# A change to a kernel

A Trainium2 kernel in Tile for eight cores. Each change is traced through the code before it is run; then its result is given, and at the end why.

## The inputs

From the reference program:

~~~python
kernel_name = 'mk_adaln_d1_jaxref_r8_3ce4e8'
_drawn_inputs = setup_float32
def setup_float32(seed: int=0):
    np.random.seed(seed)
    _w = jnp.asarray
    def _L0_attn_setup():
        import jax, jax.numpy as jnp
        import numpy as np
        B, S, D = (4, 256, 128)
        H = 16
        HD = D // H
        key = jax.random.key(0)
        ks = jax.random.split(key, 5)
        x = jax.random.normal(ks[0], (B, S, D), dtype=jnp.float32)
        w_qkv = jax.random.normal(ks[1], (3 * D, D), dtype=jnp.float32) * (1.0 / np.sqrt(D))
        b_qkv = jax.random.normal(ks[2], (3 * D,), dtype=jnp.float32) * 0.01
        w_out = jax.random.normal(ks[3], (D, D), dtype=jnp.float32) * (1.0 / np.sqrt(D))
        b_out = jax.random.normal(ks[4], (D,), dtype=jnp.float32) * 0.01
        return {'x': x, 'w_qkv': w_qkv, 'b_qkv': b_qkv, 'w_out': w_out, 'b_out': b_out}
    _L0_attn_in = _L0_attn_setup()
    def _L0_ffn_setup():
        import jax, jax.numpy as jnp
        import numpy as np
        import math
        DMODEL = 128
        DFF = 512
        NUM_EXPERTS = 8
        TOPK = 2
        CAP_FACTOR = 1.25
        EPS = 1.1920929e-07
        def _trunc_normal(key, shape, fan_in, scale=1.0):
            std = scale * (1.0 / fan_in) ** 0.5
            return jax.random.truncated_normal(key, -2.0, 2.0, shape, jnp.float32) * std
        key = jax.random.key(0)
        ks = jax.random.split(key, 5)
        return {'x': jax.random.normal(ks[0], (2, 256, DMODEL), jnp.float32), 'router_weight': _trunc_normal(ks[1], (NUM_EXPERTS, DMODEL), DMODEL), 'ff_pre_act_weight': _trunc_normal(ks[2], (NUM_EXPERTS, DFF, DMODEL), DMODEL), 'gate_weight': _trunc_normal(ks[3], (NUM_EXPERTS, DFF, DMODEL), DMODEL), 'ff_post_act_weight': _trunc_normal(ks[4], (NUM_EXPERTS, DMODEL, DFF), DFF)}
    _L0_ffn_in = _L0_ffn_setup()
    _L0_c = _w((lambda *s: np.random.randn(*s).astype(np.float32) * 0.05)(4, 128))
    _L0_wmod = _w((lambda *s: np.random.randn(*s).astype(np.float32) * 0.05)(128, 6 * 128) * 128 ** (-0.5))
    _d = {'L0_attn_x': _L0_attn_in['x'], 'L0_attn_w_qkv': _L0_attn_in['w_qkv'], 'L0_attn_b_qkv': _L0_attn_in['b_qkv'], 'L0_attn_w_out': _L0_attn_in['w_out'], 'L0_attn_b_out': _L0_attn_in['b_out'], 'L0_ffn_router_weight': _L0_ffn_in['router_weight'], 'L0_ffn_ff_pre_act_weight': _L0_ffn_in['ff_pre_act_weight'], 'L0_ffn_gate_weight': _L0_ffn_in['gate_weight'], 'L0_ffn_ff_post_act_weight': _L0_ffn_in['ff_post_act_weight'], 'L0_c': _L0_c, 'L0_wmod': _L0_wmod}
    _x0 = _d['L0_attn_x']
    _d['L0_attn_x'] = jax.random.normal(jax.random.fold_in(jax.random.key(0), 1), (4, 1024, 128), dtype=_x0.dtype)
    del _x0
    return _d
def setup_float32(seed=0):
    import zlib
    import numpy as np
    out = dict(_drawn_inputs(seed))
    spreads = {}
    factors = {'L0_attn_b_qkv': 8.0, 'L0_attn_b_out': 8.0}
    for name, (base, spread) in spreads.items():
        noise = np.random.default_rng([zlib.crc32(name.encode()), seed]).standard_normal(out[name].shape)
        drawn = base * np.exp(spread * noise) if base else spread * noise
        out[name] = jnp.asarray(drawn.astype(out[name].dtype))
    for name, factor in factors.items():
        out[name] = (out[name] * factor).astype(out[name].dtype)
    return out
def setup_inputs():
    return {k: jnp.asarray(v).astype(jnp.bfloat16) for k, v in setup_float32(0).items()}
~~~

## The kernel

This version passes the check below. Lines that stand in the diff are not repeated here, as marked.

~~~python
import contextlib
import numpy as np
import ml_dtypes
import concourse.bass as bass
import concourse.tile as tile
from concourse import mybir
from concourse.kernels.custom_comms.mesh import tile_mesh_allgather_device
F32 = mybir.dt.float32
BF = mybir.dt.bfloat16
ALU = mybir.AluOpType
ACTF = mybir.ActivationFunctionType
AX = mybir.AxisListType
GROUPS = [list(range(8))]
ALLC = ("core_a", "core_b", "hbm")
NEG = -1.0e30
CAP = 64
def input_shard_spec():
    return {
        "L0_attn_x": (("core_a", "core_b"), None, None),
        "L0_c": (("core_a", "core_b"), None),
        "L0_ffn_ff_pre_act_weight": (ALLC, None, None),
        "L0_ffn_gate_weight": (ALLC, None, None),
        "L0_ffn_ff_post_act_weight": (ALLC, None, None),
    }
def _consts():
    ident = np.eye(128, dtype=np.float32)
    tri = np.triu(np.ones((128, 128), np.float32), 1)
    iota = np.tile(np.arange(1, CAP + 1, dtype=np.float32)[None, :], (128, 1))
    ones = np.ones((128, 128), np.float32)
    hm = np.zeros((128, 16), np.float32)
    for h in range(16):
        hm[8 * h : 8 * h + 8, h] = 1.0
    shared = np.concatenate([ident, hm, tri, iota, ones], axis=1)
    per = []
    for p in (0, 1):
        k = np.arange(128)[:, None]
        q = np.arange(64)[None, :]
        m = np.where(k < 64, (k <= q), p == 1).astype(np.float32)
        perm = np.roll(np.eye(128, dtype=np.float32), 64 * p, axis=1)
        per.append(np.concatenate([perm, m, m], axis=1))
    return (
        shared.astype(ml_dtypes.bfloat16),
        np.stack(per).astype(ml_dtypes.bfloat16),
    )
def kernel(tc, ins, outs):
    nc = tc.nc
    x_d = ins["L0_attn_x"]
    wqkv_d, bqkv_d = ins["L0_attn_w_qkv"], ins["L0_attn_b_qkv"]
    wo_d, bo_d = ins["L0_attn_w_out"], ins["L0_attn_b_out"]
    rw_d = ins["L0_ffn_router_weight"]
    wpre_d, wgate_d, wpost_d = (
        ins["L0_ffn_ff_pre_act_weight"],
        ins["L0_ffn_gate_weight"],
        ins["L0_ffn_ff_post_act_weight"],
    )
    c_d, wmod_d = ins["L0_c"], ins["L0_wmod"]
    out_d = outs[0]
    shared_np, per_np = _consts()
    cs_d = nc.inline_tensor(shared_np, name="cshared")
    cm_d = nc.inline_tensor(per_np, name="cper")
    with (
        contextlib.ExitStack() as stack,
# ... lines 63 to 69 stand in the diff
    ):
        dum = cp.tile([128, 1], F32, name="dum")
        half = cp.tile([128, 1], F32, name="half")
        xt = cp.tile([128, 8, 128], BF, name="xt")
        xn = x_d[0].rearrange("(j t) d -> t j d", t=128)
        cc_ = cp.tile([128, 1], BF, name="ccol")
        wmod = cp.tile([128, 768], BF, name="wmod")
        cs0 = cp.tile([128, 144], BF, name="cs0")
        cs1 = cp.tile([128, 320], BF, name="cs1")
        ident, hm16 = cs0[:, 0:128], cs0[:, 128:144]
        tri, iota1, ones = cs1[:, 0:128], cs1[:, 128:192], cs1[:, 192:320]
        wq_n = cp.tile([128, 3, 128], BF, name="wq_n")
        bq = cp.tile([128, 4], BF, name="bq")
        cper = cp.tile([128, 256], BF, name="cper")
        perm, mk128 = cper[:, 0:128], cper[:, 128:256]
        we_n = cp.tile([128, 3, 512], BF, name="we_n")
        xv2 = x_d[0].rearrange("(m s h i) d -> s h i m d", s=2, h=2, i=64)
        xo = cp.tile([128, 4, 128], BF, name="xo")
        wo_n = cp.tile([128, 128], BF, name="wo_n")
        rw_n = cp.tile([8, 128], BF, name="rw_n")
        V = cp.tile([128, 8, 16, 9], BF, name="V")
        mine = [cp.tile([128, 128], BF, name=f"mine{i}") for i in range(4)]
        every = [cp.tile([128, 8, 128], BF, name=f"every{i}") for i in range(4)]
        wmine = cp.tile([128, 1536], BF, name="wmine")
        wall = cp.tile([128, 8, 1536], BF, name="wall")
        mhalf = half[:]
        cc = stack.enter_context(tc.collective(replica_groups=GROUPS, shared_outs=[wall[:]] + [t[:] for t in every], sems=5))
        wsem, *osem = cc.sems
        ET = mybir.EngineType
        sched = stack.enter_context(contextlib.ExitStack())
        sched.enter_context(tc.manual_schedule(engines={ET.PE, ET.Activation, ET.DVE, ET.Pool, ET.SP}))
        nc.sync.dma_start(out=xt[:, 0:2], in_=xn[:, 0:2])
        nc.vector.memset(dum[:], 0.0)
        nc.vector.memset(half[:], -0.5)
        nc.scalar.activation(dum[:], dum[:], ACTF.Exp)
        nc.scalar.dma_start(out=cc_[:], in_=c_d.rearrange("a p -> p a"))
        nc.sync.dma_start(out=wmod[:], in_=wmod_d[:, :])
        nc.scalar.dma_start(out=cs0[:], in_=cs_d[:, 0:144])
        nc.scalar.dma_start(out=wq_n[:], in_=wqkv_d.rearrange("(k o) d -> o k d", k=3))
        nc.gpsimd.dma_start(out=bq[:, 0:3], in_=bqkv_d.rearrange("(k o) -> o k", k=3))
        par = nc.sync.partition_id() % 2
        nc.sync.dma_start(out=cper[:], in_=cm_d[bass.ds(par, 1)].squeeze(0))
        nc.scalar.dma_start(out=xt[:, 2:4], in_=xn[:, 2:4])
        nc.sync.dma_start(out=xt[:, 4:8], in_=xn[:, 4:8])
        nc.sync.dma_start(out=cs1[:], in_=cs_d[:, 144:464])
        nc.sync.dma_start(
            out=we_n[:, 0].rearrange("p (c d) -> p c d", c=4),
            in_=wgate_d[0].rearrange("(c f) d -> f c d", c=4),
        )
        nc.sync.dma_start(
            out=we_n[:, 1].rearrange("p (c d) -> p c d", c=4),
            in_=wpre_d[0].rearrange("(c f) d -> f c d", c=4),
        )
        nc.sync.dma_start(out=we_n[:, 2], in_=wpost_d[0])
        nc.sync.dma_start(out=wo_n[:], in_=wo_d[:, :])
        nc.sync.dma_start(out=rw_n[:], in_=rw_d[:, :])
        nc.sync.dma_start(out=bq[:, 3:4], in_=bo_d.rearrange("(o k) -> o k", k=1))
        nc.sync.dma_start(out=xo[0:64], in_=xv2[1][bass.ds(par, 1)].squeeze(0))
        nc.sync.dma_start(out=xo[64:128], in_=xv2[0][bass.ds(par, 1)].squeeze(0))
        st = cp.tile([128, 8, 6], F32, name="st1")
        mv = cp.tile([128, 8, 2], F32, name="mv1")
        rstd = cp.tile([128, 8], F32, name="rstd1")
        ve = cp.tile([128, 8], F32, name="ve1")
        xh = cp.tile([128, 8, 128], BF, name="xh")
        hT = cp.tile([128, 8, 128], BF, name="hT")
        QT = cp.tile([128, 512], BF, name="QT")
        KT = cp.tile([128, 1024], BF, name="KT")
        Qb = cp.tile([128, 4, 16, 128], BF, name="Qb")
        wT = cp.tile([128, 3, 128], BF, name="wT")
        mod = cp.tile([128, 8], F32, name="mod")
        oc = cp.tile([128, 2], F32, name="oc")
        qb = cp.tile([128, 2], F32, name="qb")
        gg = cp.tile([128, 2], F32, name="gg")
        hm = cp.tile([128, 16, 128], BF, name="hm_x")
        def gg_chain():
            sgn = sp.tile([128, 2], F32, name="sgn")
            gv = mod[:, 2:6:3]
            nc.vector.tensor_scalar(sgn[:], gv, 0.0, 2.0, ALU.is_ge, ALU.mult)
            nc.vector.tensor_scalar(sgn[:], sgn[:], -1.0, None, ALU.add)
            nc.vector.tensor_tensor(gg[:], gv, sgn[:], ALU.mult)
            nc.vector.scalar_tensor_tensor(gg[:], gg[:], 0.25, sgn[:], ALU.max, ALU.mult)
# ... lines 151 to 156 stand in the diff
        def ln_xh(a, b):
            for j in range(a, b):
                nc.vector.tensor_scalar(xh[:, j], xt[:, j], mv[:, j, 0:1], rstd[:, j : j + 1], ALU.subtract, ALU.mult)
        def perm_mm(tp, a, b):
            for j in range(a, b):
                nc.tensor.matmul(tp[:, (j - a) * 128 : (j - a + 1) * 128], lhsT=xh[:, j], rhs=perm, start=True, stop=True, skip_group_check=True)
        def q_mm(ps, i):
            nc.tensor.matmul(ps[:, 0:64], lhsT=wT[:, 0], rhs=hT[:, 2 * i + 1, 0:64], start=True, stop=True, skip_group_check=True)
            nc.tensor.matmul(ps[:, 64:128], lhsT=wT[:, 0], rhs=hT[:, 2 * i, 0:64], start=True, stop=True, skip_group_check=True)
        def qb_mul(eng, i, a, b):
            eng.tensor_tensor(Qb[:, i, a:b], QT[:, i * 128 : (i + 1) * 128].unsqueeze(1).to_broadcast([128, b - a, 128]), hm[:, a:b], ALU.mult)
        def v_evac(eng, ps, a, b):
            o, n = V[:, a:b, :, 0:8], ps.rearrange("p (j h e) -> p j h e", j=b - a, h=16)
            if eng is nc.scalar:
                eng.activation(o, n, ACTF.Copy)
            else:
                eng.tensor_copy(o, n)
        th = sp.tile([128, 1], F32, name="cth")
        nc.scalar.activation(th[:], cc_[:], ACTF.Tanh, scale=0.5)
        ln_stats(0, 2)
        th2 = sp.tile([128, 1], F32, name="cth2")
        nc.vector.tensor_scalar(th2[:], th[:], 0.5, 0.5, ALU.mult, ALU.add)
        sc = sp.tile([128, 1], BF, name="csil")
        nc.vector.tensor_tensor(sc[:], th2[:], cc_[:], ALU.mult)
        modp = psM.tile([128, 512], F32, name="m", tag="m")
        tpw = psS.tile([128, 2048], BF, name="tpw", tag="S")
        for k in range(6):
            nc.tensor.matmul(modp[:, k : k + 1], lhsT=wmod[:, k * 128 : (k + 1) * 128], rhs=sc[:], start=(k == 0), stop=True, skip_group_check=True)
        for k in range(3):
            nc.tensor.transpose(tpw[:, k * 128 : (k + 1) * 128], wq_n[:, k, :], ident)
        nc.scalar.activation(hm[:, 0:8], hm16[:, 0:8].unsqueeze(2).to_broadcast([128, 8, 128]), ACTF.Copy)
# ... lines 188 to 209 stand in the diff
            nc.tensor.matmul(ps0[:, 512 + j * 128 : 640 + j * 128], lhsT=hT[:, j], rhs=wT[:, 2], start=True, stop=True, skip_group_check=True)
# ... lines 211 to 216 stand in the diff
        ln_xh(2, 4)
# ... lines 218 to 238 stand in the diff
            yield 1, False, False
            ps2 = psS.tile([128, 1024], F32, name="psk", tag="S")
            for t, i in enumerate(tiles):
                q_mm(ps2[:, t * 128 : t * 128 + 128], i)
# ... lines 243 to 264 stand in the diff
            dg = cp.tile([128, 128], BF, name="dg")
            nc.vector.tensor_scalar(dg[:], ident, gg[:, 1:2], None, ALU.mult)
            bog = sp.tile([128, 2], F32, name="bog")
            nc.vector.tensor_tensor(bog[:, 0:1], bq[:, 3:4], gg[:, 0:1], ALU.mult)
            yield 1, True, False
# ... lines 270 to 291 stand in the diff
            yield 1, False, False
        ov = out_d.rearrange("b (m s h i) d -> s m i h b d", s=2, h=2, i=64)
        cnt = {"d": 0, "z": 0}
        mk = mk128.unsqueeze(1).to_broadcast([128, 2, 128])
        def tile_units(i):
# ... lines 297 to 303 stand in the diff
                        for s in range(2):
                            h = hh * 4 + bk * 2 + s
                            pieces.append((bk, s * 256, h, 0, 0, 128))
                            pieces.append((bk, s * 256 + 128, h, 1, 0, 64))
                    vw = lambda t: t[:].rearrange("p b (s c) -> p b s c", s=2)[:, :, :, 0:192]
                    ms = []
                    for bk in range(2):
                        ms.append((nc.vector, lambda t, bk=bk: t[:, bk].rearrange("p (s c) -> p s c", s=2)[:, :, 64:192], mk))
                    out.append((i, pieces, pt, vw, ms))
                return out
            if i == 1:
                segs = [([0, 1, 2, 3], 0, True)]
            elif i == 2:
                segs = [([0, 1, 2], 0, False), ([3, 4, 5], 128, True)]
            else:
                segs = [([0, 1, 2, 3], 0, False), ([4, 5, 6, 7], 0, True)]
            for hp in range(8):
                for js, off, dg_ in segs:
                    pieces = []
                    for bk in range(2):
                        h = hp * 2 + bk
                        col = off
                        for j in js:
                            w = 64 if j == 2 * i + 1 else 128
# ... lines 328 to 334 stand in the diff
                        pt = None
                        ms = []
                    vw = lambda t, off=off, col=col: t[:, :, off:col]
                    out.append((i, pieces, pt, vw, ms))
            return out
        def emit_qk(u):
            i, pieces = u[0], u[1]
            S = psS.tile([128, 2, 512], F32, name="Sc", tag="S")
            for (bk, col, h, j, qo, w) in pieces:
                nc.tensor.matmul(
                    S[:, bk, col : col + w],
                    lhsT=KT[:, j * 128 : (j + 1) * 128],
                    rhs=Qb[:, i, h, qo : qo + w],
                    start=True, stop=True, skip_group_check=True,
                )
            return S
        def emit_exp(u, S):
            pt = u[2]
            if pt is None:
                pt = ppool.tile([128, 2, 512], BF, name="Pf")
            nc.scalar.activation(u[3](pt), u[3](S), ACTF.Exp)
            for (eng, sl, m_) in u[4]:
                eng.tensor_tensor(sl(pt), sl(pt), m_, ALU.mult)
            return pt
        def emit_pv(u, pt, y, first):
            for (bk, col, h, j, qo, w) in u[1]:
                nc.tensor.matmul(
                    y[:, h, :], lhsT=pt[:, bk, col : col + 128], rhs=V[:, j, h, :],
# ... lines 363 to 431 stand in the diff
            yield 1, False, False
            acts = []
            gps = {}
            PT = wp.tile([128, 4, 128], BF, name="PT")
            def gp_mm(k):
                gp = gps[k] = psS.tile([128, 2, 512], F32, name="gp", tag="S")
                for m in range(2):
                    for e in range(2):
                        for c in range(4):
                            o = (c * 2 + e) * CAP
                            nc.tensor.matmul(
                                gp[:, m, o : o + CAP],
                                lhsT=wall[:, 2 * k + e, m * 512 + c * 128 : m * 512 + (c + 1) * 128],
                                rhs=hG[:, 2 * k + e], start=True, stop=True, skip_group_check=True,
                            )
# ... lines 447 to 477 stand in the diff
                        nc.tensor.matmul(
                            pe[64 * e : 64 * e + 64, k], lhsT=acts[k][:, c, e],
# ... lines 480 to 493 stand in the diff
            cc.wait_inc(osem[i], 16, acquire=[every[i][:]], expected_ns=3000)
            ev = every[i][:].rearrange("p (b h) d -> p b h d", h=2)
            for s in range(2):
                for hh in range(2):
                    eng = nc.scalar if hh and i == 3 else nc.sync
                    eng.dma_start(out=ov[s, i, :, hh], in_=ev[64 * (1 - s) : 64 * (1 - s) + 64, :, hh])
            yield 1, False, False
        lanes = []
        clock = [0]
        mlock = [None]
        def run_lanes(final=False):
            for ln in list(lanes):
                while ln in lanes and (final or ln["t"] <= clock[0]):
                    if ln["m"] and mlock[0] not in (None, ln["g"]):
                        break
                    try:
                        gap, need, hold_m = next(ln["g"])
                        if hold_m:
                            mlock[0] = ln["g"]
                        elif mlock[0] is ln["g"]:
                            mlock[0] = None
                        ln["t"], ln["m"] = clock[0] + gap, need
                    except StopIteration:
                        lanes.remove(ln)
# ... lines 518 to 556 stand in the diff
        sched.close()
~~~

## The check

Each version is built for the chip and then run in the instruction-level simulator with its race detector on. The run must end, and the outputs must be finite and agree with the reference within bounds. A version can fail by a data race, a semaphore race, a deadlock, NaN or inf, wrong values, a read of memory that it has not written, or a refusal by the build. The simulator fills memory that was never written with NaN and refuses most reads of bytes that still belong to an earlier tile. Tile gives a tile its slot at its first write; tiles of one tag take their slots in the order in which the code first writes them, while other ready work may be reordered; a deadlock over slots is found when the kernel is built. The race detector takes semaphore waits and drains, with what follows from them, as order. Queue order serves between TensorE's matmuls and transposes, except in the row-tile case below; on another engine it does not order a compute instruction's write after an earlier compute instruction's read, whatever the distance. It also counts as data races, when nothing orders them, two engines on one PSUM bank and 32-partition quadrant, reads included; two matmuls from different row tiles of one tiling mode into one bank and quadrant; and two Pool instructions in which different Q7 cores both read or both write the same 16 partitions, the cores being counted from each operand's start partition. A wait on an engine's compute instruction covers its earlier compute instructions. Most reads of SBUF or PSUM bytes last written under another tensor's name are refused, padding included.

## Change 1, to the kernel above

~~~diff
--- before.py
+++ after.py
@@ -63,7 +63,7 @@
         tc.tile_pool(name="const", bufs=1) as cp,
         tc.tile_pool(name="work", bufs=2) as wp,
         tc.tile_pool(name="small", bufs=3) as sp,
-        tc.tile_pool(name="pp", bufs=3) as ppool,
+        tc.tile_pool(name="pp", bufs=4) as ppool,
         tc.tile_pool(name="psS", bufs=3, space=bass.MemoryType.PSUM) as psS,
         tc.tile_pool(name="psY", bufs=1, space=bass.MemoryType.PSUM) as psY,
         tc.tile_pool(name="psM", bufs=1, space=bass.MemoryType.PSUM) as psM,
@@ -151,6 +151,7 @@
         def ln_stats(a, b):
             for j in range(a, b):
                 nc.vector.bn_stats(st[:, j], xt[:, j])
+            for j in range(a, b):
                 nc.vector.bn_aggr(mv[:, j], st[:, j])
             nc.vector.tensor_scalar(ve[:, a:b], mv[:, a:b, 1], 1e-5, None, ALU.add)
             nc.gpsimd.tensor_tensor(rstd[:, a:b], ve[:, a:b], mhalf.to_broadcast([128, b - a]), ALU.pow)
@@ -188,22 +189,22 @@
         nc.scalar.activation(mod[:, 0:6], modp[:, 0:6], ACTF.Copy)
         ln_xh(0, 2)
         nc.vector.tensor_scalar(oc[:], mod[:, 1:5:3], 1.0, None, ALU.add)
+        nc.gpsimd.tensor_scalar(qb[:, 0:1], bq[:, 0:1], 8.0 ** -0.5, None, ALU.mult)
+        nc.gpsimd.tensor_copy(qb[:, 1:2], bq[:, 1:2])
         ln_stats(2, 4)
         gg_chain()
         nc.scalar.activation(wT[:].rearrange("p a b -> p (a b)"), tpw[:, 0:384], ACTF.Copy)
-        nc.gpsimd.tensor_scalar(qb[:, 0:1], bq[:, 0:1], 8.0 ** -0.5, None, ALU.mult)
-        nc.gpsimd.tensor_copy(qb[:, 1:2], bq[:, 1:2])
-        Pd = [cp.tile([128, 2, 512], BF, name=f"Pd{n}") for n in range(3)]
-        P0 = [cp.tile([128, 2, 512], BF, name=f"P0{n}") for n in range(2)]
+        Pd = [cp.tile([128, 2, 512], BF, name=f"Pd{n}") for n in range(4)]
+        P0 = [cp.tile([128, 2, 512], BF, name=f"P0{n}") for n in range(3)]
         for t in P0:
             nc.gpsimd.memset(t[:, :, 192:256], 0.0)
             nc.gpsimd.memset(t[:, :, 448:512], 0.0)
         nc.gpsimd.memset(V[:, :, :, 8:9], 1.0)
         ps0 = psS.tile([128, 1024], F32, name="ps0", tag="S")
         ps1 = psS.tile([128, 1024], F32, name="ps1", tag="S")
-        nc.scalar.activation(hm[:, 8:16], hm16[:, 8:16].unsqueeze(2).to_broadcast([128, 8, 128]), ACTF.Copy)
         perm_mm(ps0, 0, 2)
         nc.scalar.activation(hT[:, 0:2].rearrange("p a b -> p (a b)"), ps0[:, 0:256], ACTF.Identity, bias=mod[:, 0:1], scale=oc[:, 0:1])
+        nc.scalar.activation(hm[:, 8:12], hm16[:, 8:12].unsqueeze(2).to_broadcast([128, 4, 128]), ACTF.Copy)
         q_mm(ps1[:, 0:128], 0)
         nc.tensor.matmul(ps1[:, 512:768], lhsT=wT[:, 1], rhs=hT[:, 0:2].rearrange("p a b -> p (a b)"), start=True, stop=True, skip_group_check=True)
         for j in range(2):
@@ -211,6 +212,7 @@
         nc.scalar.activation(QT[:, 0:128], ps1[:, 0:128], ACTF.Identity, bias=qb[:, 0:1], scale=8.0 ** -0.5)
         nc.vector.tensor_scalar(KT[:, 0:256], ps1[:, 512:768], qb[:, 1:2], None, ALU.add)
         qb_mul(nc.vector, 0, 0, 4)
+        nc.scalar.activation(hm[:, 12:16], hm16[:, 12:16].unsqueeze(2).to_broadcast([128, 4, 128]), ACTF.Copy)
         v_evac(nc.scalar, ps0[:, 512:768], 0, 2)
         for z in range(1, 4):
             qb_mul(nc.vector, 0, 4 * z, 4 * z + 4)
@@ -218,21 +220,19 @@
         for t in Pd:
             nc.gpsimd.memset(t[:, :, 448:512], 0.0)
         ln_stats(4, 8)
-        sched.close()
-        sched.enter_context(tc.manual_schedule(engines={ET.PE, ET.Activation, ET.Pool}))
         woT = cp.tile([128, 136], BF, name="woT")
         rwT = woT[:, 128:136]
         dgs = cp.tile([128, 128], BF, name="dgs")
         gbb = cp.tile([128, 128], F32, name="gbb")
-        def prep(a, b, tiles, dve_hT, qeng):
+        def prep(a, b, tiles, late):
             n = b - a
-            if dve_hT:
+            if late:
                 ln_xh(a, b)
-                yield 1, False, False
             ps = psS.tile([128, 1024], F32, name="psx", tag="S")
             perm_mm(ps, a, b)
             o = hT[:, a:b].rearrange("p a b -> p (a b)")
-            if dve_hT:
+            if late:
+                yield 1, False, False
                 nc.vector.tensor_scalar(o, ps[:, 0 : n * 128], oc[:, 0:1], mod[:, 0:1], ALU.mult, ALU.add)
             else:
                 nc.scalar.activation(o, ps[:, 0 : n * 128], ACTF.Identity, bias=mod[:, 0:1], scale=oc[:, 0:1])
@@ -243,22 +243,22 @@
             nc.tensor.matmul(ps2[:, 512 : 512 + n * 128], lhsT=wT[:, 1], rhs=o, start=True, stop=True, skip_group_check=True)
             for j in range(a, b):
                 nc.tensor.matmul(ps[:, 512 + (j - a) * 128 : 640 + (j - a) * 128], lhsT=hT[:, j], rhs=wT[:, 2], start=True, stop=True, skip_group_check=True)
+            yield 1, False, False
             q0 = tiles[0] * 128
+            nc.scalar.activation(QT[:, q0 : q0 + len(tiles) * 128], ps2[:, 0 : len(tiles) * 128], ACTF.Identity, bias=qb[:, 0:1], scale=8.0 ** -0.5)
             nc.vector.tensor_scalar(KT[:, a * 128 : b * 128], ps2[:, 512 : 512 + n * 128], qb[:, 1:2], None, ALU.add)
-            yield 1, False, False
-            nc.scalar.activation(QT[:, q0 : q0 + len(tiles) * 128], ps2[:, 0 : len(tiles) * 128], ACTF.Identity, bias=qb[:, 0:1], scale=8.0 ** -0.5)
-            if qeng is nc.vector:
-                for z in range(4):
-                    qb_mul(qeng, tiles[0], 4 * z, 4 * z + 4)
-            else:
-                add(pool_qb(tiles), 0)
             v_evac(nc.vector, ps[:, 512 : 512 + n * 128], a, b)
-            yield 1, False, False
+            if late:
+                add(pool_qb([3]), 4)
+            for z in range(4):
+                if z % 2 == 0:
+                    yield 1 if late else 0, False, False
+                qb_mul(nc.vector, tiles[0], 4 * z, 4 * z + 4)
         def pool_qb(tiles):
             for i in tiles:
                 for z in range(4):
                     qb_mul(nc.gpsimd, i, 4 * z, 4 * z + 4)
-                    yield 1 if i == 2 else 2, False, False
+                    yield 2, False, False
         def misc_setup():
             wo_s = cp.tile([128, 128], BF, name="wo_s")
             nc.vector.tensor_scalar(wo_s[:], wo_n[:], gg[:, 0:1], None, ALU.mult)
@@ -270,22 +270,24 @@
             tp = psM.tile([128, 1024], BF, name="m", tag="m")
             nc.tensor.transpose(tp[:, 0:128], wo_s[:], ident)
             nc.tensor.transpose(tp[:, 128:136], rw_n[:], ident[0:8, 0:8])
+            yield 1, False, True
             nc.vector.tensor_copy(woT[:], tp[:, 0:136])
-            yield 1, True, False
             bcp = psM.tile([128, 512], F32, name="m", tag="m")
             nc.tensor.matmul(bcp[:, 0:128], lhsT=ones, rhs=dg[:], start=True, stop=True, skip_group_check=True)
             nc.tensor.matmul(bcp[:, 128:129], lhsT=woT[:, 0:128], rhs=bq[:, 2:3], start=True, stop=True, skip_group_check=True)
+            yield 1, False, True
             nc.vector.tensor_tensor(bog[:, 1:2], bog[:, 0:1], bcp[:, 128:129], ALU.add)
             nc.vector.tensor_scalar(dgs[:], ident, bog[:, 1:2], None, ALU.mult)
             nc.vector.tensor_copy(gbb[:], bcp[:, 0:128])
             yield 1, False, False
         def weights():
             for m in range(3):
+                yield 0, True, False
                 tp = psM.tile([128, 1024], BF, name="m", tag="m")
                 for c in range(4):
                     nc.tensor.transpose(tp[:, c * 128 : (c + 1) * 128], we_n[:, m, c * 128 : (c + 1) * 128], ident)
+                yield 1, False, True
                 nc.vector.tensor_copy(wmine[:, m * 512 : (m + 1) * 512], tp[:, 0:512])
-                yield 1, True, False
             yield 1, False, False
             cc.remote_dma_broadcast_einops(wall[:], wmine[:], remote_sem=wsem, repeat="R p f -> S p R f")
             cc.wait_inc(wsem, 16, acquire=[wall[:]], expected_ns=9000)
@@ -297,7 +299,7 @@
             out = []
             if i == 0:
                 for hh in range(4):
-                    pt = P0[cnt["z"] % 2]
+                    pt = P0[cnt["z"] % 3]
                     cnt["z"] += 1
                     pieces = []
                     for bk in range(2):
@@ -328,7 +330,7 @@
                             pieces.append((bk, col, h, j, 0, w))
                             col += w
                     if dg_:
-                        pt = Pd[cnt["d"] % 3]
+                        pt = Pd[cnt["d"] % 4]
                         cnt["d"] += 1
                         ms = [(nc.vector, lambda t: t[:, :, 320:448], mk)]
                     else:
@@ -363,69 +365,69 @@
                     start=first, stop=True, skip_group_check=True,
                 )
                 first = False
-        def norm(y):
+        def post(i, y):
             rD = sp.tile([128, 16], F32, name="rD")
             nc.vector.reciprocal(rD[:], y[:, :, 8])
             yn = wp.tile([128, 16, 8], BF, name="yn")
             nc.vector.tensor_tensor(yn[:], y[:, :, 0:8], rD[:].unsqueeze(2).to_broadcast([128, 16, 8]), ALU.mult)
-            return yn
-        def post(i, yn):
+            yield 0, True, False
             tp = psM.tile([128, 1024], BF, name="m", tag="m")
             nc.tensor.transpose(tp[:, 0:128], yn[:].rearrange("p a b -> p (a b)"), ident)
+            yield 1, False, True
             yT = wp.tile([128, 128], BF, name="yT")
             nc.vector.tensor_copy(yT[:], tp[:, 0:128])
-            yield 1, True, False
             po = psM.tile([128, 512], F32, name="m", tag="m")
             nc.tensor.matmul(po[:, 0:128], lhsT=ones, rhs=dgs[:], start=True, stop=False)
             nc.tensor.matmul(po[:, 0:128], lhsT=yT[:], rhs=woT[:, 0:128], start=False, stop=True)
+            yield 1, False, True
             x1 = wp.tile([128, 128], F32, name="x1")
             nc.vector.tensor_tensor(x1[:], xo[:, i], po[:, 0:128], ALU.add)
             st2 = sp.tile([128, 6], F32, name="st2")
             nc.vector.bn_stats(st2[:], x1[:])
             mv2 = sp.tile([128, 2], F32, name="mv2")
             nc.vector.bn_aggr(mv2[:], st2[:])
-            rs = sp.tile([128, 1], F32, name="rs2")
             ve2 = sp.tile([128, 1], F32, name="ve2")
             nc.vector.tensor_scalar(ve2[:], mv2[:, 1:2], 1e-5, None, ALU.add)
+            rs = sp.tile([128, 1], F32, name="rs2")
             nc.gpsimd.tensor_tensor(rs[:], ve2[:], mhalf, ALU.pow)
-            yield 3, True, False
+            yield 1, True, False
             xh2 = wp.tile([128, 128], BF, name="xh2")
             nc.vector.tensor_scalar(xh2[:], x1[:], mv2[:, 0:1], rs[:], ALU.subtract, ALU.mult)
             tp = psM.tile([128, 1024], BF, name="m", tag="m")
             nc.tensor.transpose(tp[:, 0:128], xh2[:], ident)
-            yield 1, True, False
+            yield 1, False, True
             h2T = wp.tile([128, 128], BF, name="h2T")
             nc.vector.tensor_scalar(h2T[:], tp[:, 0:128], oc[:, 1:2], mod[:, 3:4], ALU.mult, ALU.add)
             pl = psM.tile([128, 512], F32, name="m", tag="m")
             nc.tensor.matmul(pl[:, 0:8], lhsT=h2T[:], rhs=rwT, start=True, stop=True)
-            lg = sp.tile([128, 8], F32, name="lg")
-            nc.vector.tensor_copy(lg[:], pl[:, 0:8])
+            yield 1, False, True
             m8 = sp.tile([128, 8], F32, name="m8")
-            nc.vector.max(m8[:], lg[:])
+            nc.vector.max(m8[:], pl[:, 0:8])
             M = sp.tile([128, 8], BF, name="M")
-            nc.vector.tensor_scalar(M[:], lg[:], m8[:, 1:2], None, ALU.is_ge)
+            nc.vector.tensor_scalar(M[:], pl[:, 0:8], m8[:, 1:2], None, ALU.is_ge)
             nh = sp.tile([128, 1], F32, name="nh")
             nc.vector.tensor_scalar(nh[:], m8[:, 1:2], -0.5, None, ALU.mult)
-            yield 1, True, False
+            E1 = sp.tile([128, 8], F32, name="E1")
+            nc.vector.tensor_scalar(E1[:], pl[:, 0:8], m8[:, 0:1], None, ALU.is_equal)
             pp = psM.tile([128, 512], F32, name="m", tag="m")
             nc.tensor.matmul(pp[:, 0:8], lhsT=tri, rhs=M[:], start=True, stop=True)
+            yield 1, False, True
             T = sp.tile([128, 1], F32, name="T")
             nc.scalar.activation(T[:], m8[:, 0:1], ACTF.Tanh, bias=nh[:], scale=0.5)
             pm = sp.tile([128, 8], BF, name="pm")
             nc.vector.scalar_tensor_tensor(pm[:], pp[:, 0:8], 1.0, M[:], ALU.add, ALU.mult)
             P = wp.tile([128, 8, CAP], BF, name="P")
             nc.vector.tensor_tensor(P[:], pm[:].unsqueeze(2).to_broadcast([128, 8, CAP]), iota1.unsqueeze(1).to_broadcast([128, 8, CAP]), ALU.is_equal)
+            pg = psM.tile([128, 512], F32, name="m", tag="m")
+            nc.tensor.matmul(pg[:], lhsT=xh2[:], rhs=P[:].rearrange("p a b -> p (a b)"), start=True, stop=True)
             w2 = sp.tile([128, 1], F32, name="w2")
             nc.vector.tensor_scalar(w2[:], T[:], -0.5, 0.5, ALU.mult, ALU.add)
             A = sp.tile([128, 8], F32, name="A")
-            nc.vector.tensor_scalar(A[:], lg[:], m8[:, 0:1], T[:], ALU.is_equal, ALU.mult)
+            nc.vector.tensor_scalar(A[:], E1[:], T[:], w2[:], ALU.mult, ALU.add)
             W = sp.tile([128, 8], BF, name="W")
-            nc.vector.scalar_tensor_tensor(W[:], A[:], w2[:], M[:], ALU.add, ALU.mult)
+            nc.vector.tensor_tensor(W[:], A[:], M[:], ALU.mult)
             Pw = wp.tile([128, 8, CAP], BF, name="Pw")
             nc.gpsimd.tensor_tensor(Pw[:], P[:], W[:].unsqueeze(2).to_broadcast([128, 8, CAP]), ALU.mult)
-            yield 1, True, False
-            pg = psM.tile([128, 512], F32, name="m", tag="m")
-            nc.tensor.matmul(pg[:], lhsT=xh2[:], rhs=P[:].rearrange("p a b -> p (a b)"), start=True, stop=True)
             yield 1, False, True
             hG = wp.tile([128, 8, CAP], BF, name="hG")
             nc.scalar.activation(hG[:].rearrange("p a b -> p (a b)"), pg[:], ACTF.Identity, bias=mod[:, 3:4], scale=oc[:, 1:2])
@@ -447,31 +449,32 @@
             def silu(k):
                 gp = gps[k]
                 t = wp.tile([128, 512], BF, name="tanh")
+                a = wp.tile([128, 4, 2, CAP], BF, name=f"a{k}")
+                acts.append(a)
                 if i == 3:
                     nc.scalar.activation(t[:], gp[:, 0], ACTF.Silu)
-                    a = wp.tile([128, 4, 2, CAP], BF, name=f"a{k}")
                     nc.vector.tensor_tensor(a[:].rearrange("p a b c -> p (a b c)"), gp[:, 1], t[:], ALU.mult)
-                    acts.append(a)
                     return
                 nc.scalar.activation(t[:], gp[:, 0], ACTF.Tanh, scale=0.5)
                 u = wp.tile([128, 512], BF, name="u")
                 nc.vector.scalar_tensor_tensor(u[:], t[:], 1.0, gp[:, 0], ALU.add, ALU.mult)
-                a = wp.tile([128, 4, 2, CAP], BF, name=f"a{k}")
                 nc.vector.scalar_tensor_tensor(a[:].rearrange("p a b c -> p (a b c)"), gp[:, 1], 0.5, u[:], ALU.mult, ALU.mult)
-                acts.append(a)
             gp_mm(0)
             yield 1, True, False
+            silu(0)
             tp = psM.tile([128, 1024], BF, name="m", tag="m")
             for kk in range(4):
                 nc.tensor.transpose(tp[:, kk * 128 : (kk + 1) * 128], Pw[:, 2 * kk : 2 * kk + 2].rearrange("p a b -> p (a b)"), ident)
+            gp_mm(1)
+            yield 1, False, True
             nc.vector.tensor_copy(PT[:].rearrange("p a b -> p (a b)"), tp[:, 0:512])
-            for k in range(4):
+            for k in range(1, 4):
                 silu(k)
                 if k < 3:
                     gp_mm(k + 1)
-                    yield 1, False, False
-            yield 1, True, False
-            pe = psM.tile([128, 4, 128], F32, name="m", tag="m")
+                yield 1, False, False
+            fin = psS.tile([128, 2, 512], F32, name="fin", tag="S")
+            pe = fin[:, 0].rearrange("p (a b) -> p a b", a=4)
             for k in range(4):
                 for e in range(2):
                     for c in range(4):
@@ -480,14 +483,14 @@
                             rhs=wall[:, 2 * k + e, 1024 + c * 128 : 1024 + (c + 1) * 128],
                             start=(k == 0 and c == 0), stop=(c == 3), skip_group_check=True,
                         )
+            yield 1, False, False
             eo = wp.tile([128, 4, 128], BF, name="eo")
-            nc.scalar.activation(eo[:], pe[:], ACTF.Copy)
-            yield 1, True, False
-            pf = psM.tile([128, 512], F32, name="m", tag="m")
+            nc.scalar.activation(eo[:], pe, ACTF.Copy)
             for k in range(4):
-                nc.tensor.matmul(pf[:, 0:128], lhsT=PT[:, k], rhs=eo[:, k], start=(k == 0), stop=(k == 3))
+                nc.tensor.matmul(fin[:, 1, 0:128], lhsT=PT[:, k], rhs=eo[:, k], start=(k == 0), stop=(k == 3))
+            yield 1, False, False
             fg = wp.tile([128, 128], F32, name="fg")
-            nc.vector.tensor_tensor(fg[:], pf[:, 0:128], gbb[:], ALU.mult)
+            nc.vector.tensor_tensor(fg[:], fin[:, 1, 0:128], gbb[:], ALU.mult)
             nc.vector.tensor_tensor(mine[i][:], x1[:], fg[:], ALU.add)
             yield 1, False, False
             cc.remote_dma_broadcast_einops(every[i][:], mine[i][:], remote_sem=osem[i], repeat="R p f -> S p R f")
@@ -518,39 +521,46 @@
                         if mlock[0] is ln["g"]:
                             mlock[0] = None
         def add(g, delay=0):
-            lanes.append({"g": g, "t": clock[0] + delay, "m": True})
+            lanes.append({"g": g, "t": clock[0] + delay, "m": False})
         def drain(g):
             while any(ln["g"] is g for ln in lanes):
                 run_lanes()
                 clock[0] += 1
-        preps = {1: prep(2, 4, [1], False, nc.vector), 2: prep(4, 8, [2, 3], True, nc.gpsimd)}
+        preps = {1: prep(2, 4, [1], False), 2: prep(4, 8, [2, 3], True)}
         add(preps[1])
-        add(weights(), 1)
-        add(misc_setup(), 2)
+        add(weights())
+        add(misc_setup(), 4)
         add(preps[2], 3)
         units = [u for i in range(4) for u in tile_units(i)]
-        y, prev = None, -1
+        N = len(units)
         S = emit_qk(units[0])
+        y = None
+        pts = {}
+        def pv(n):
+            nonlocal y
+            i = units[n][0]
+            first = n == 0 or units[n - 1][0] != i
+            if first:
+                y = psY.tile([128, 16, 9], F32, name="y")
+            emit_pv(units[n], pts.pop(n), y, first)
+            if n + 1 == N or units[n + 1][0] != i:
+                add(post(i, y))
         for n, u in enumerate(units):
-            i = u[0]
-            if n + 1 < len(units):
+            if n + 1 < N:
                 ni = units[n + 1][0]
-                if ni != i and ni in preps:
+                if ni != u[0] and ni in preps:
                     drain(preps[ni])
                 Sn = emit_qk(units[n + 1])
-            pt = emit_exp(u, S)
-            first = i != prev
-            if first and y is not None:
-                add(post(prev, norm(y)), 1)
-            prev = i
             run_lanes()
             clock[0] += 1
-            if first:
-                y = psY.tile([128, 16, 9], F32, name="y")
-            emit_pv(u, pt, y, first)
+            pts[n] = emit_exp(u, S)
+            if n:
+                pv(n - 1)
             S = Sn
+        run_lanes()
+        clock[0] += 1
         nc.scalar.activation(dum[:], dum[:], ACTF.Silu)
-        add(post(3, norm(y)))
+        pv(N - 1)
         while lanes:
             run_lanes()
             clock[0] += 1
~~~

### Trace

1. Hunks in order.
 - `pp` goes from 3 to 4 slots.
 - `ln_stats` splits its loop into all `bn_stats`, then all `bn_aggr`.
 - The preamble moves the two `qb` writes earlier. `Pd` grows from 3 to 4, `P0` from 2 to 3. `hm[:, 8:16]` is written in two halves.
 - The reopening of `sched` goes, so DVE and SP keep code order to the end.
 - `prep` gets new segments. `pool_qb` covers tile 3 only.
 - `misc_setup`, `weights` and `post` hold the `m` slot across yields. `lg` goes and `E1` comes. `pe` and `pf` become the two halves of `fin`, tag `S`.
 - `add` starts lanes with `"m": False`.
 - The main loop runs lanes before `emit_exp` and delays `pv` by one unit.

2. Space. Growth is one `Pf`, one `Pd` and one `P0`, each 2 x 512 x 2 = 2048 bytes per partition. The largest tiles are `wall` at 24576, `Qb` at 16384, and `Pd` at 8192. Everything printed stays far below the roughly 208 KiB usable. In PSUM, `S` is 3 x 4096 bytes = 6 banks, plus one each for `y` and `m`, 8 in all. `fin`, [128, 2, 512] F32, is 4096 bytes and fits its tag.

3. New `P0` and `Pd` members: are their padding columns written? `for t in P0` sets 192:256 and 448:512, and `for t in Pd` sets 448:512, over the whole lists. In a `P0` unit the w=64 piece at col 128 is read as 128:256; exp fills up to 192 and the memset fills the rest. In a `Pd` unit the last piece ends at 448 (i=1: 3*128+64; i=2: 128+3*128-64) and is read to 512. The modulos `% 3` and `% 4` match the lists.

4. `hm`. `qb_mul(nc.vector, 0, 4*z, ...)` with z=2 reads hm 8:12 and z=3 reads 12:16. Both ACT writes stand above them. `qb` reads `bq[:, 0:2]`, loaded by the Pool DMA at the top, and stands before its first use in QT. `bn_aggr` j reads `st[:, j]`, written by the first loop.

5. Is the single `m` slot ever first written before the previous tile's last read in code? `weights`: `yield 0, True, False`, then transposes, `yield 1, False, True`, copy, and only then release. `misc_setup`: tp is held, `woT` copies it, bcp is written in the same segment, held, read, and released. `post`: tp, po, then `yield 1, True, False` after x1; tp, pl, pp, pg are held in a chain, each read before its successor's first write. `hG` reads pg before the lock is dropped. The Pw transposes follow `yield 1, True, False`, and PT is copied before the lock goes. Each lock is taken only by a segment entered with need set, or by its owner. No cycle here.

6. The `y` slot. Unit 3 ends tile 0: `pv(3)` runs in iteration 4 and adds `post(0, y)` with t=5. Iteration 5 calls `run_lanes` before `pv(4)` writes the new y. Could the lock hold `post` back? `"m": False` lets its first segment (`reciprocal`, `yn`) run even while `misc_setup` holds `m`. Both reads of y therefore precede the new write. The same holds at units 11 and 27.

7. The `S` slots. `emit_exp` now follows `run_lanes`, so S_n and S_(n+1) are both live when a lane runs. Does `prep`, with psx and psk, need a fourth slot?
 - n=0: S_0, S_1, psx fill three.
 - n=1: S_1, S_2, psx are live and psk is wanted. PE stops at `q_mm(ps2...)` until exp(1) frees S_1. That segment puts nothing on ACT or DVE, because `yield 1, False, False` now stands before the QT activation. ACT holds only hT, exp(0), exp(1), so exp(1) runs and PE moves on.
 - n=2: S_3 waits with S_2, psx, psk live. ACT does QT and DVE does KT and `v_evac`, none needing S_3. Those release psx and psk.
 - n=5, prep 2: the same, with exp(5) freeing S_5. `late` takes hT on DVE a segment earlier. exp(5) needs `Pd[1]`, unused so far.
 The suspected deadlock closes on that moved yield.

8. Lanes through the middle. prep 2 issues ps at clock 3, hT at 4, psk at 5, KT at 6, `qb_mul` at 7 and 8. `pool_qb([3])` starts at 10 and its last piece is at 16, before unit 28 is emitted at n=27. So `Qb[:, 3]` is written in time, as is `Qb[:, 2]`, needed at n=11. `drain` finds both preps finished.

9. `gp` and `fin`. post(0) takes `m` at 7 and issues gp 0 at 15. post(1) holds `m` from 14 to 16, so post(0) waits until 17 with gp 0 live: S_17, gp 0, S_18 are three. In that segment `silu(0)` reads gp 0 before `gp_mm(1)` asks for a slot; its ACT read precedes exp(17) in ACT order. fin comes about 21 and is read about 22 and 23. At 23 gp 0 of post(1) is a fourth tile, freed by `fg` or exp(23), neither of which needs it. No cycle.

10. `fin` in detail. pe occupies bank 0 with `start=(k == 0 and c == 0)` per 64-partition half, so each half clears its own quadrants. Later k meet clear bits and overwrite, as the Trainium skill's PSUM page describes. pf sits in bank 1 columns 0:128 with its own start at k=0. `eo` on ACT reads bank 0 while nothing writes it, and pf needs `eo`.

11. Routing values. Old: W = ((lg==max)*T + w2)*M. New: E1 = (pl==max), A = E1*T + w2, W = A*M. These are equal. T and w2 are F32 [128,1], the shared dtype that two pointer scalars require. `max` and the comparisons take a single PSUM input on VectorE, which is legal; Pool receives only SBUF operands (`Pw`, `rs`). All pl readers precede pp.

12. Work-tile slots. x1 lives from 9 to 23 for post(0), 16 to 30 for post(1), and from about 31 for post(2); two slots suffice. hG, P and Pw of consecutive posts overlap by at most two. Pf is read one unit after it is written, with four slots.

13. SP and DVE in code order. Each core broadcasts `mine[i]` before `cc.wait_inc(osem[i], ...)`, in the same order on all cores, so code order on SP creates no cross-core wait ahead of its own send. The engine on which `wait_inc` sits is not printed; the printed order is sound for any of them.

14. Tail. `run_lanes`, then `pv(N - 1)` with `pts[43]` set at n=43, then post(3) drains. `nonlocal y` binds the kernel's `y`. `norm` and `qeng` have no remaining users.

15. Weighing. No fault was found. The riskiest access is psk written as a fourth `S` tile while exp(n) is still ahead; the yield before the QT activation lets exp(n) free the slot. A pass is forecast.

Verdict before the run: it passes the check (chance of passing: 82 in 100).

### Result

The version passed the check.

## Why change 1 passed

A near version deadlocked:

~~~text
concourse.bass_interp.DeadlockException: Deadlock detected!
Tile y_455 (needed by I-456, InstMatmult from kernel.py::362) is waiting for a slot of tag 'y' (without tag= or offset=, a tile's tag is its name) of pool 'psY' (bufs=1); all of that tag's slots are held by y_331.
If the tiles on a line above must be live at the same time, raise bufs= for their tag or give some of them another tag.
Core 0, ins I-457, InstMatmult from kernel.py::362 deadlocked waiting for instruction I-456, InstMatmult from kernel.py::362 to start in instruction I-457
[cut]
~~~

From that version to this one:

~~~diff
--- before.py
+++ after.py
@@ -283,4 +283,5 @@
         def weights():
             for m in range(3):
+                yield 0, True, False
                 tp = psM.tile([128, 1024], BF, name="m", tag="m")
                 for c in range(4):
@@ -521,5 +522,5 @@
                             mlock[0] = None
         def add(g, delay=0):
-            lanes.append({"g": g, "t": clock[0] + delay, "m": True})
+            lanes.append({"g": g, "t": clock[0] + delay, "m": False})
         def drain(g):
             while any(ln["g"] is g for ln in lanes):
~~~

The case turns on a rule in the message: tag `y` of `psY` has one slot, so tile 0's `y` must be read out before tile 1's can be written.

`pv(3)` in iteration 4 adds `post(0, y)` at clock 5. `misc_setup`, added with delay 4 and earlier in `lanes`, takes `mlock` at clock 5 and frees it at 7. Iteration 5 calls `run_lanes()`, then `pv(4)` writes the new y.

With `"m": False`, the first segment of `post`, `reciprocal` and the `yn` multiply, still runs at 5. It uses no `m` tile; `yield 0, True, False` asks for the lock afterwards.

The near version's `"m": True` makes `if ln["m"] and mlock[0] not in (None, ln["g"])` hold that segment until 7. The readers of the old y then follow the matmul into the new one. On DVE they stand behind `bog`'s read of `bcp`, whose matmul on PE is behind that blocked matmul. The message shows `y_455` waiting on `y_331` and I-457 behind I-456 on PE; the DVE side of the cycle is read from the code. Tile found it in the build, so nothing reached a chip.

The trace in hindsight. The forecast was right. Step 6 decided it: it asked whether the lock could hold `post` back and closed on `"m": False` with `misc_setup` holding `m`, exactly the near version's fault. Recounted, its clock 5 and its units 11 and 27, the last of tiles 1 and 2, agree with the code, as do the lane times of steps 8, 9 and 12. Step 15 ranked psk as riskiest, though the near version broke at `y`; no run shown leaves out psk's yield. Step 13 left the engine of `wait_inc` open; by default it executes nothing. Step 14's claim about remaining users can be checked, since every marked line stands in the diff; step 2's 8192 bytes for `Pd` is the sum of four tiles of 2048. The pass settles the `S` slot doubts of steps 7 and 9 for the build.

To carry over. When generator lanes share a lock and a single-slot tile is read in a lane's first segment, check by clock that this segment can run while another lane holds the lock, before the code writes the next tile of that tag.
